# A change to a kernel

A Trainium2 kernel in Tile. Each change is traced through the code before it is run; then its result is given, and at the end why.

## The inputs

From the reference program:

~~~python
kernel_name = 'mk_sandwich_d1_jaxref_r4_06d1b7'
~~~

The reference program's inputs, by name, type and shape:

~~~text
L0_attn_x: float32 [8, 512, 256]
L0_attn_in_proj_w: float32 [1024, 256]
L0_attn_conv_w: float32 [512, 1, 4]
L0_attn_conv_b: float32 [512]
L0_attn_x_proj_w: float32 [33, 512]
L0_attn_dt_proj_w: float32 [512, 1]
L0_attn_dt_proj_b: float32 [512]
L0_attn_A_log: float32 [512, 16]
L0_attn_D: float32 [512]
L0_attn_out_proj_w: float32 [256, 512]
L0_ffn_Wq: float32 [16, 256, 64]
L0_ffn_Wk: float32 [16, 256, 64]
L0_ffn_Wv: float32 [16, 8, 256, 64]
L0_ffn_Wo: float32 [16, 8, 64, 256]
L0_ffn_Wsel_v: float32 [16, 8, 256]
L0_ffn_Wsel_o: float32 [16, 8, 256]
L0_ffn_ln1_g: float32 [256]
L0_ffn_ln1_b: float32 [256]
L0_ffn_ln2_g: float32 [256]
L0_ffn_ln2_b: float32 [256]
L0_ffn_W1: float32 [256, 1024]
L0_ffn_b1: float32 [1024]
L0_ffn_W2: float32 [1024, 256]
L0_ffn_b2: float32 [256]
~~~

## The kernel

This version passes the check below. Lines that stand in the diff are not repeated here, as marked.

~~~python
# ... lines 1 to 4 stand in the diff
from concourse import mybir
from concourse._compat import with_exitstack
from concourse.masks import make_identity
F32 = mybir.dt.float32
AF = mybir.ActivationFunctionType
ALU = mybir.AluOpType
AX = mybir.AxisListType
PSUM = bass.MemoryType.PSUM
P = 128
B, S, D = 8, 512, 256
ND = D // P
NT = S // P
DI, NS, KC = 512, 16, 4
NC = DI // P
NG = 2
H, HP, E, F = 16, 64, 8, 1024
NF = F // P
NROT, BASE = 32, 10000.0
EPS = 1e-5
# ... lines 24 to 79 stand in the diff
    tc: tile.TileContext,
    x: bass.AP,
    m_in: bass.AP,
    m_chan: bass.AP,
    m_x: bass.AP,
    m_dt: bass.AP,
    m_out: bass.AP,
    wqk: bass.AP,
    wv: bass.AP,
    wo: bass.AP,
    wsel: bass.AP,
    w1: bass.AP,
    b1: bass.AP,
    w2: bass.AP,
    rows: bass.AP,
    rope: bass.AP,
    turn: bass.AP,
    out: bass.AP,
):
    nc = tc.nc
    const = ctx.enter_context(tc.tile_pool(name="const", bufs=1))
# ... lines 101 to 112 stand in the diff
        pool = lambda name, bufs, **kw: ctx.enter_context(tc.tile_pool(name=name, bufs=bufs, **kw))
        const = pool("const1", 1)
        wpool = pool("weights", 2)
        seq = pool("seq", 2)
        big = pool("big", 7)
        half = pool("half", 5)
        work = pool("work", 2)
        one = pool("one", 1)
        step = pool("step", 2)
        small = pool("small1", 4)
        psum = pool("psum", 3, space=PSUM)
        psum_a = pool("psum_a", 1, space=PSUM)
        x1_d = [tc.dram_tile([P, NT, D], F32, name=f"x1_d_{b}") for b in range(B)]
        go_d = [tc.dram_tile([H * E, S], F32, name=f"go_d_{b}") for b in range(B)]
# ... lines 127 to 164 stand in the diff
        def to_features(to, frm, name):
            ps = banks(f"ps_tr_{name}")
            for c in range(ND):
                for t in range(NT):
                    nc.tensor.transpose(ps[:, c, bass.ts(t, P)], frm[:, t, bass.ts(c, P)], ident)
            nc.scalar.copy(to, ps)
        das = [const.tile([P, NG, S], F32, name=f"da_{i}") for i in range(2)]
        for da in das:
# ... lines 173 to 191 stand in the diff
                ps = banks(f"ps_in_{b}_{m}")
                for i in range(2):
                    for c in range(ND):
                        nc.tensor.matmul(
                            ps[:, i, :], lhsT=w[:, c, bass.ts(i, P)], rhs=xt[:, c, :],
                            start=(c == 0), stop=(c == ND - 1),
# ... lines 198 to 225 stand in the diff
                    px[: 2 * NS + 1, 0, :], lhsT=w_x[:, m, :], rhs=xc[:, m, :],
                    start=(m == 0), stop=(m == NC - 1),
                )
            pe(3.42)
            bcd = half.tile([2 * NS + 1, S], F32, tag="half", name=f"bcd_{b}")
            nc.scalar.copy(bcd, px[: 2 * NS + 1, 0, :])
            nc.sync.dma_start(out=bc_d[b], in_=bcd)
            row = half.tile([P, S], F32, tag="half", name=f"row_{b}")
            nc.sync.dma_start(
                out=row, in_=bc_d[b][2 * NS : 2 * NS + 1, :].to_broadcast([P, S])
            )
            yield 8.0
            dt = one.tile([P, NC, S], F32, tag="dt", name=f"dt_{b}")
            dtx = one.tile([P, NC, S], F32, tag="dtx", name=f"dtx_{b}")
            us, lns = [], []
            for m in range(0, NC, 2):
                u = big.tile([P, 2, S], F32, tag="big", name=f"u_{b}_{m}")
                for i in range(2):
                    v = dict(scale=w_dt[:, m + i : m + i + 1], bias=chan[:, m + i, DTB : DTB + 1])
                    nc.scalar.activation(u[:, i, :], row, AF.Abs, **v)
                    nc.scalar.activation(dt[:, m + i, :], row, AF.Relu, **v)
                    yield 1.4
                nc.scalar.activation(u, u, AF.Exp, scale=-1.0)
                us.append(u)
                yield 1.1
            for m in range(0, NC, 2):
                lns.append(big.tile([P, 2, S], F32, tag="big", name=f"ln_{b}_{m}"))
                nc.scalar.activation(lns[-1], us[m // 2], AF.Ln, bias=1.0)
            yield 2.5
            for m in range(0, NC, 2):
# ... lines 256 to 271 stand in the diff
                g, m = k // NC * NG, k % NC
                for j in range(NG):
                    nc.scalar.activation(
                        das[k % 2][:, j, 1:S], dt[:, m, 1:S], AF.Exp,
                        scale=decay[:, m, g + j : g + j + 1],
                    )
            def add(k, h, j):
                nc.gpsimd.dma_start(out=xc[:, k % NC, :], in_=h[:, j, :], accum_op=ALU.add)
            scanning.add(b)
            steps = NS // NG * NC
            decays(0)
            hs = {}
            for k in range(steps):
                g, m = k // NC * NG, k % NC
                if m == 0:
                    bt = step.tile([P, NG, S], F32, tag="bt", name=f"bt_{b}_{g}")
                    ct = step.tile([P, NG, S], F32, tag="ct", name=f"ct_{b}_{g}")
                    for to, r in ((bt, g), (ct, NS + g)):
                        nc.sync.dma_start(
                            out=to.rearrange("p n s -> p (n s)"),
                            in_=bc_d[b][r : r + NG, :].rearrange("n s -> (n s)").unsqueeze(0)
# ... lines 293 to 320 stand in the diff
                sz.append(big.tile([P, 2, S], F32, tag="big", name=f"sz_{b}_{m}"))
                nc.scalar.activation(sz[-1], ps, AF.Silu)
# ... lines 323 to 332 stand in the diff
                nc.sync.dma_start(out=w[-1], in_=m_out[:, m : m + 2, :])
            po = banks(f"ps_out_{b}").rearrange("p a (t d) -> p (a t) d", d=D)
            for t in range(NT):
                for m in range(NC):
                    nc.tensor.matmul(
                        po[:, t, :], lhsT=xc[:, m, bass.ts(t, P)], rhs=w[m // 2][:, m % 2, :],
                        start=(m == 0), stop=(m == NC - 1),
                    )
# ... lines 341 to 362 stand in the diff
            for t in range(NT):
                for c in range(ND):
                    nc.tensor.matmul(
                        ps[:, t // 2, bass.ts(t % 2, 2 * H * E)], lhsT=xt[:, c, bass.ts(t, P)],
# ... lines 367 to 420 stand in the diff
                    ps[:, 0, bass.ts(t, P)], gt[:, t].rearrange("p h e -> p (h e)"), ident
                )
            pe(0.6)
            go = half.tile([P, S], F32, tag="half", name=f"go_{b}")
            nc.scalar.copy(go, ps[:, 0, :])
            nc.sync.dma_start(out=go_d[b], in_=go)
            gated.add(b)
        class Pair:
            def __init__(self, b, pair):
                self.b, self.pair, self.id = b, pair, f"{b}_{pair}"
                self.xt, self.gv = state[b]
                self.p, self.og = {}, {}
            def project(self):
                w = wpool.tile([P, 2, ND, P], F32, tag="wqk", name=f"wqk_{self.id}")
                nc.sync.dma_start(out=w, in_=wqk_d[self.pair])
                ps = banks(f"ps_qk_{self.id}")
                for i in range(2):
                    for c in range(ND):
                        nc.tensor.matmul(
                            ps[:, i, :], lhsT=w[:, i, c, :], rhs=self.xt[:, c, :],
# ... lines 441 to 455 stand in the diff
                        nc.gpsimd.dma_start(
                            out=self.qk[to : to + NROT // 2].rearrange("p i s -> p (i s)"),
                            in_=self.sin[frm : frm + NROT // 2].rearrange("p i s -> p (i s)"),
                            accum_op=ALU.add,
                        )
            def scores(self, t):
                if t == 0:
                    self.pt = one.tile([P, 2, NT, S], F32, tag="pt", name=f"pt_{self.id}")
                ps = banks(f"ps_s_{self.id}_{t}")
                for j in range(2):
                    feats = slice(j * HP, j * HP + HP)
                    nc.tensor.matmul(
                        ps[:, j, :], lhsT=self.qk[feats, 0, bass.ts(t, P)], rhs=self.qk[feats, 1, :],
                        start=True, stop=True,
# ... lines 470 to 490 stand in the diff
                    for i in range(NT):
                        nc.tensor.transpose(
# ... lines 493 to 500 stand in the diff
                    self.v = one.tile([P, 2, NT, HP], F32, tag="v", name=f"v_{self.id}")
                j, t = k // 2, k % 2 * 2
                if t == 0:
                    self.wv = wpool.tile([P, ND, E * HP], F32, tag="wv", name=f"wv_{self.id}_{j}")
                    nc.sync.dma_start(out=self.wv, in_=wv[2 * self.pair + j])
                ps = banks(f"ps_v_{self.id}_{k}")
                for i in range(2):
                    for c in range(ND):
                        nc.tensor.matmul(
                            ps[:, i, :], lhsT=self.xt[:, c, bass.ts(t + i, P)],
# ... lines 511 to 519 stand in the diff
                nc.gpsimd.tensor_tensor(ve[:, :, 0:4], ve[:, :, 0:4], ve[:, :, 4:8], ALU.add)
                nc.gpsimd.tensor_tensor(ve[:, :, 0:2], ve[:, :, 0:2], ve[:, :, 2:4], ALU.add)
                nc.gpsimd.tensor_tensor(
                    self.v[:, j, t : t + 2, :], ve[:, :, 0], ve[:, :, 1], ALU.add
                )
            def attend(self):
                po = banks(f"ps_o_{self.id}")
                for t in range(NT):
                    for j in range(2):
                        nc.tensor.matmul(
                            po[j * HP : j * HP + HP, 0, :], lhsT=self.v[:, j, t, :],
                            rhs=self.pt[:, j, t, :], start=(t == 0), stop=(t == NT - 1),
                        )
                pe(4.4)
# ... lines 534 to 540 stand in the diff
                    r = (2 * self.pair + j) * E + 2 * q
                    nc.sync.dma_start(
                        out=gb[j * HP : j * HP + HP].rearrange("p e s -> p (e s)"),
                        in_=go_d[self.b][r : r + 2, :].rearrange("e s -> (e s)")
# ... lines 545 to 551 stand in the diff
                pa, q, i = sums[self.b], k // 2, k % 2
                if i == 0:
                    w = self.wo = wpool.tile(
                        [P, 2, D], F32, tag="wo", name=f"wo_{self.id}_{q}"
                    )
                    for j in range(2):
                        nc.sync.dma_start(
                            out=w[j * HP : j * HP + HP],
                            in_=wo[2 * self.pair + j][:, q, :].rearrange("(i p) d -> p i d", i=2),
                        )
                for c in range(ND):
                    nc.tensor.matmul(
                        pa[:, c, :], lhsT=self.wo[:, i, bass.ts(c, P)], rhs=self.og[q][:, i, :],
                        start=(self.pair == 0 and k == 0),
                        stop=(self.pair == H // 2 - 1 and k == E - 1),
# ... lines 567 to 578 stand in the diff
            ps = ps.rearrange("p a (t d) -> p (a t) d", d=D)
            for t in range(NT):
                for c in range(ND):
                    nc.tensor.transpose(ps[:, t, bass.ts(c, P)], acc[:, c, bass.ts(t, P)], ident)
# ... lines 583 to 603 stand in the diff
                hid = []
                for f in range(0, NF // 2, 2):
                    ps = banks(f"ps_f1_{b}_{k}_{f}")
                    h = big.tile([P, 2, S], F32, tag="big", name=f"hid_{b}_{k}_{f}")
                    for i in range(2):
                        at = k * NF // 2 + f + i
                        for c in range(ND):
                            nc.tensor.matmul(
                                ps[:, i, :], lhsT=w[:, c, bass.ts(f + i, P)], rhs=yt[:, c, :],
                                start=(c == 0), stop=(c == ND - 1),
                            )
                        pe(1.71)
                        nc.scalar.activation(
                            h[:, i, :], ps[:, i, :], AF.Relu, bias=b1_t[:, at : at + 1]
                        )
                    hid.append(h)
                    yield 6.0
                w = big.tile([P, NF // 2, D], F32, tag="big", name=f"w2_{b}_{k}")
                nc.sync.dma_start(out=w, in_=w2[:, k * NF // 2 : (k + 1) * NF // 2, :])
                ps = banks(f"ps_f2_{b}_{k}").rearrange("p a (t d) -> p (a t) d", d=D)
                for t in range(NT):
                    for f in range(NF // 2):
                        nc.tensor.matmul(
                            ps[:, t, :], lhsT=hid[f // 2][:, f % 2, bass.ts(t, P)], rhs=w[:, f, :],
                            start=(f == 0), stop=(f == NF // 2 - 1),
                        )
# ... lines 630 to 652 stand in the diff
                order_of.run(lambda: b in state)
                pairs[b, pair] = Pair(b, pair)
# ... lines 655 to 661 stand in the diff
                    if last:
                        last.add_output(part)
                elif isinstance(part, str):
                    {"v": n.values, "s": n.scores, "t": n.turn_over}[part[0]](int(part[1]))
                else:
                    part()
# ... lines 668 to 676 stand in the diff
            for b in range(B):
                for pair in range(H // 2):
# ... lines 679 to 685 stand in the diff
                    last = now
            order_of.run(lambda: 1 in last.og)
# ... lines 688 to 695 stand in the diff
    ang = inv[:, None] * np.arange(S, dtype=np.float32)[None, :]
    cos, sin = np.ones((HP, S), np.float32), np.zeros((HP, S), np.float32)
    cos[:NROT] = np.tile(np.cos(ang), (2, 1))
    sin[:NROT] = np.tile(np.sin(ang), (2, 1))
    rope = np.stack([np.tile(cos, (2, 1)), np.tile(sin, (2, 1))], 1)
    turn = np.zeros((P, P), np.float32)
    for h in range(2):
        for i in range(half):
            a, b = h * HP + i, h * HP + half + i
            turn[b, a] = -1.0
            turn[a, b] = 1.0
    return rope, turn
def _laid_out(np, v):
    v = {k: np.asarray(a) for k, a in v.items()}
    m = {k[len("L0_attn_"):]: a for k, a in v.items() if k.startswith("L0_attn_")}
    f = {k[len("L0_ffn_"):]: a for k, a in v.items() if k.startswith("L0_ffn_")}
    def blocks(a):
        return np.moveaxis(a.reshape(-1, P, *a.shape[1:]), 0, 1)
    chan = np.concatenate(
        [m["conv_w"][:, 0, :]] + [m[k][:, None] for k in ("conv_b", "dt_proj_b", "D")] + [m["A_log"]], 1
    )
    x_rows = np.concatenate([m["x_proj_w"][1:], m["x_proj_w"][:1]], 0)
    qk = np.stack([f["Wq"], f["Wk"]], 0).reshape(2, H // 2, 2, ND, P, HP)
    qk = qk.transpose(1, 4, 0, 3, 2, 5).reshape(H // 2, P, 2, ND, P)
    wv = f["Wv"].reshape(H, E, ND, P, HP).transpose(0, 3, 2, 1, 4).reshape(H, P, ND, E * HP)
    wo = f["Wo"].reshape(H, E // 2, P, D).transpose(0, 2, 1, 3)
    sel = np.stack([f["Wsel_v"], f["Wsel_o"]], 0).reshape(2 * H * E, D)
    rope, turn = _constants(np)
    return {
        "x": m["x"],
        "m_in": blocks(m["in_proj_w"].T),
        "m_chan": blocks(chan),
        "m_x": blocks(x_rows.T),
        "m_dt": m["dt_proj_w"].reshape(1, DI),
        "m_out": blocks(m["out_proj_w"].T),
        "wqk": qk,
        "wv": wv,
        "wo": wo,
        "wsel": blocks(sel.T),
        "w1": blocks(f["W1"]),
        "b1": blocks(f["b1"]),
        "w2": blocks(f["W2"]),
        "rows": np.concatenate([f[k] for k in ("ln1_g", "ln1_b", "ln2_g", "ln2_b", "b2")])[None],
        "rope": rope,
        "turn": turn,
    }
def kernel(**inputs):
    import numpy as np
    import concourse.bacc as bacc
    from concourse.bass_utils import run_bass_kernel_spmd
    nc = bacc.Bacc("TRN2", target_bir_lowering=False, num_devices=1)
    arrays, args = {}, []
    for name, a in _laid_out(np, inputs).items():
        a = np.ascontiguousarray(a)
        arrays[f"in_{name}_dram"] = a
        dt = mybir.dt.from_np(a.dtype)
        args.append(nc.dram_tensor(f"in_{name}_dram", a.shape, dt, kind="ExternalInput").ap())
    args.append(nc.dram_tensor("out_dram", (B, S, D), F32, kind="ExternalOutput").ap())
    with tile.TileContext(nc) as tc:
        kernel_body(tc, *args)
    r = run_bass_kernel_spmd(nc, [arrays], core_ids=[0])
    return r.results[0]["out_dram"]
~~~

## The check

Each version is built for the chip and then run in the instruction-level simulator with its race detector on. The run must end, and the outputs must be finite and agree with the reference within bounds. A version can fail by a data race, a semaphore race, a deadlock, NaN or inf, wrong values, a read of memory that it has not written, or a refusal by the build. The simulator fills memory that was never written with NaN and refuses most reads of bytes that still belong to an earlier tile. Tile gives a tile its slot at its first write; tiles of one tag take their slots in the order in which the code first writes them, while other ready work may be reordered; a deadlock over slots is found when the kernel is built. The race detector takes semaphore waits and drains, with what follows from them, as order. Queue order serves between TensorE's matmuls and transposes, except in the row-tile case below; on another engine it does not order a compute instruction's write after an earlier compute instruction's read, whatever the distance. It also counts as data races, when nothing orders them, two engines on one PSUM bank and 32-partition quadrant, reads included; two matmuls from different row tiles of one tiling mode into one bank and quadrant; and two Pool instructions in which different Q7 cores both read or both write the same 16 partitions, the cores being counted from each operand's start partition. A wait on an engine's compute instruction covers its earlier compute instructions. Most reads of SBUF or PSUM bytes last written under another tensor's name are refused, padding included.

## Change 1, to the kernel above

~~~diff
--- before.py
+++ after.py
@@ -1,4 +1,5 @@
 import heapq
+import math
 from contextlib import ExitStack
 import concourse.bass as bass
 import concourse.tile as tile
@@ -24,56 +25,83 @@
 X0 = 6.5
 S0 = 0.99849881774
 FAR = 1e30
-STEP, ALONE = 9.6, 4.8
+LEAST = 0.5
+NS_PER_COL = {"tensor_tensor_scan": 2.2, "reciprocal": 6.4, "bn_stats": 1.5}
 MANUAL = {mybir.EngineType.PE, mybir.EngineType.DVE, mybir.EngineType.Activation, mybir.EngineType.Pool}
 CW, CB, DTB, DD, AL = 0, 4, 5, 6, 7
 NCH = AL + NS
 class _Norm:
-    def __init__(self, nc, const, pool):
-        self.nc, self.pool = nc, pool
+    def __init__(self, nc, vector, const, pool):
+        self.nc, self.vector, self.pool = nc, vector, pool
         self.power = const.tile([P, NT], F32, name="minus_half")
         nc.gpsimd.memset(self.power, -0.5)
     def __call__(self, out, rows):
-        nc, n = self.nc, len(rows)
+        nc, vector, n = self.nc, self.vector, len(rows)
         st = self.pool.tile([P, n, 6], F32, tag="ln_st", name="ln_st")
         mv = self.pool.tile([P, n, 2], F32, tag="ln_mv", name="ln_mv")
         rs = self.pool.tile([P, n], F32, tag="ln_rs", name="ln_rs")
         for i, r in enumerate(rows):
-            nc.vector.bn_stats(st[:, i, :], r)
-            nc.vector.bn_aggr(mv[:, i, :], st[:, i, :])
-            yield 0.7
-        nc.vector.tensor_scalar(rs, mv[:, :, 1], EPS, None, ALU.add)
+            vector.bn_stats(st[:, i, :], r)
+            vector.bn_aggr(mv[:, i, :], st[:, i, :])
+            yield 0.0
+        vector.tensor_scalar(rs, mv[:, :, 1], EPS, None, ALU.add)
         nc.gpsimd.tensor_tensor(rs, rs, self.power[:, :n], ALU.pow)
-        yield 2.2
+        yield 1.5
         for i, r in enumerate(rows):
-            nc.vector.tensor_scalar(
+            vector.tensor_scalar(
                 out[:, i, :], r, mv[:, i, 0:1], rs[:, i : i + 1], ALU.subtract, ALU.mult
             )
-            yield 0.7
+            yield 0.1
 class _Order:
     def __init__(self):
-        self.now, self.n, self.queue = 0.0, 0, []
+        self.now, self.n, self.queue, self.rest = 0.0, 0, [], []
+        self.here, self.vec = 0.0, 0.0
     def pe(self, us):
         self.now += us
-    def at(self, time, do):
-        heapq.heappush(self.queue, (time, self.n, do))
+        self.here = self.now
+    def vector(self, us):
+        self.vec = max(self.vec, self.here) + us
+    def after(self, us, do):
+        heapq.heappush(self.queue, (self.here + us, self.n, do))
         self.n += 1
-    def after(self, us, do):
-        self.at(self.now + us, do)
-    def start(self, parts, us=0.0):
-        due = [self.now + us]
-        def go():
-            begin = self.now
-            wait = next(parts, None)
-            if wait is not None:
-                due[0] += wait + self.now - begin
-                self.at(due[0], go)
-        self.at(due[0], go)
+    def then(self, us, do):
+        heapq.heappush(self.queue, (max(self.here, self.vec) + us, self.n, do))
+        self.n += 1
+    def start(self, parts, rank, us=0.0):
+        self.rest.append([self.here + us, rank, parts])
+    def _part(self, r, at):
+        self.here, vec = at, self.vec
+        wait = next(r[2], None)
+        if wait is None:
+            self.rest.remove(r)
+        else:
+            r[0] = max(self.here, self.vec if self.vec > vec else 0.0) + wait
     def run(self, until=None):
-        while self.queue and (self.queue[0][0] <= self.now if until is None else not until()):
-            at, _, do = heapq.heappop(self.queue)
-            self.now = max(self.now, at)
-            do()
+        while until is None or not until():
+            due = self.queue[0][0] if self.queue else self.now + FAR
+            most = min(due, self.now)
+            ready = [r for r in self.rest if r[0] <= most]
+            if ready and self.vec <= most - LEAST:
+                r = min(ready, key=lambda r: r[1])
+                self._part(r, max(r[0], self.vec))
+            elif due <= self.now:
+                self.here = due
+                heapq.heappop(self.queue)[2]()
+            else:
+                self.here = self.now
+                if until is None:
+                    return
+                times = [max(r[0], self.vec + LEAST) for r in self.rest] + [due]
+                self.now = self.here = min(times)
+class _Vector:
+    def __init__(self, engine, order):
+        self.engine, self.order = engine, order
+    def __getattr__(self, name):
+        def traced(*args, **kw):
+            cols = max(math.prod(a.shape[1:]) for a in args if hasattr(a, "shape"))
+            self.order.vector(0.1 + NS_PER_COL.get(name, 1.13) * 1e-3 * cols)
+            return getattr(self.engine, name)(*args, **kw)
+        return traced
 @with_exitstack
 def kernel_body(
     ctx: ExitStack,
@@ -101,12 +129,14 @@
     small = ctx.enter_context(tc.tile_pool(name="small", bufs=3))
     ident = const.tile([P, P], F32, name="ident")
     make_identity(nc, ident)
-    norm = _Norm(nc, const, small)
+    order_of = _Order()
+    vector = _Vector(nc.vector, order_of)
+    norm = _Norm(nc, vector, const, small)
     args = (x, m_in, m_chan, m_x, m_dt, m_out, wqk, wv, wo, wsel, w1, b1, w2, rows, rope, turn)
-    _layers(tc, ident, norm, *args, out)
+    _layers(tc, ident, order_of, vector, norm, *args, out)
 def _layers(
-    tc, ident, norm, x, m_in, m_chan, m_x, m_dt, m_out, wqk, wv, wo, wsel, w1, b1, w2, rows, rope,
-    turn, out,
+    tc, ident, order_of, vector, norm, x, m_in, m_chan, m_x, m_dt, m_out, wqk, wv, wo, wsel, w1,
+    b1, w2, rows, rope, turn, out,
 ):
     nc = tc.nc
     with ExitStack() as ctx:
@@ -127,38 +157,42 @@
         bc_d = [tc.dram_tile([2 * NS + 1, S], F32, name=f"bc_d_{b}") for b in range(B)]
         wqk_d = [tc.dram_tile([P, 2, ND, P], F32, name=f"wqk_d_{i}") for i in range(H // 2)]
         chan = const.tile([P, NC, NCH], F32, name="chan")
-        nc.sync.dma_start(out=chan, in_=m_chan)
         w_x = const.tile([P, NC, 2 * NS + 1], F32, name="w_x")
-        nc.sync.dma_start(out=w_x, in_=m_x)
         w_dt = const.tile([P, NC], F32, name="w_dt")
-        nc.sync.dma_start(out=w_dt, in_=m_dt.rearrange("o (m p) -> p (o m)", p=P))
         decay = const.tile([P, NC, NS], F32, name="decay")
-        nc.scalar.activation(decay, chan[:, :, AL : AL + NS], AF.Exp)
-        nc.vector.tensor_scalar(decay, decay, -1.0, None, ALU.mult)
         w_sel = const.tile([P, ND, 2 * H * E], F32, name="w_sel")
-        nc.sync.dma_start(out=w_sel, in_=wsel)
         angle = const.tile([P, 2, 1, S], F32, name="angle")
-        nc.sync.dma_start(out=angle[:, :, 0, :], in_=rope)
-        half_turn = half.tile([P, P], F32, tag="half", name="half_turn")
-        nc.sync.dma_start(out=half_turn, in_=turn)
         sign = const.tile([P, 1], F32, name="sign")
-        nc.vector.tensor_reduce(sign, half_turn, AX.X, ALU.add)
-        nc.vector.tensor_scalar(angle[:, 1, 0, :], angle[:, 1, 0, :], sign, None, ALU.mult)
         b1_t = const.tile([P, NF], F32, name="b1_t")
-        nc.sync.dma_start(out=b1_t, in_=b1)
         rows_t = const.tile([P, 4, D], F32, name="rows_t")
-        nc.sync.dma_start(
-            out=rows_t.rearrange("p r d -> p (r d)"), in_=rows[:, : 4 * D].to_broadcast([P, 4 * D])
-        )
         g1, o1, g2, o2 = (rows_t[:, i : i + 1, :].to_broadcast([P, NT, D]) for i in range(4))
         order = const.tile([P, E], F32, name="order")
         for e in range(E):
             nc.gpsimd.memset(order[:, e : e + 1], float(E - e))
-        def scale_queries():
+        def first_constants():
+            nc.sync.dma_start(out=chan, in_=m_chan)
+            nc.sync.dma_start(out=w_x, in_=m_x)
+            nc.sync.dma_start(out=w_dt, in_=m_dt.rearrange("o (m p) -> p (o m)", p=P))
+            nc.scalar.activation(decay, chan[:, :, AL : AL + NS], AF.Exp)
+            nc.scalar.mul(decay, decay, -1.0)
+        def later_constants():
+            nc.sync.dma_start(out=w_sel, in_=wsel)
+            nc.sync.dma_start(out=angle[:, :, 0, :], in_=rope)
+            half_turn = half.tile([P, P], F32, tag="half", name="half_turn")
+            nc.sync.dma_start(out=half_turn, in_=turn)
+            nc.sync.dma_start(out=b1_t, in_=b1)
+            nc.sync.dma_start(
+                out=rows_t.rearrange("p r d -> p (r d)"),
+                in_=rows[:, : 4 * D].to_broadcast([P, 4 * D]),
+            )
+            yield 8.0
+            vector.tensor_reduce(sign, half_turn, AX.X, ALU.add)
+            vector.tensor_scalar(angle[:, 1, 0, :], angle[:, 1, 0, :], sign, None, ALU.mult)
             for i in range(H // 2):
                 w = wpool.tile([P, 2, ND, P], F32, tag="wqk", name=f"wqk_s_{i}")
                 nc.sync.dma_start(out=w, in_=wqk[i])
-                nc.vector.tensor_scalar(w[:, 0], w[:, 0], HP**-0.5, None, ALU.mult)
+                yield 6.0
+                nc.scalar.mul(w[:, 0], w[:, 0], HP**-0.5)
                 nc.sync.dma_start(out=wqk_d[i], in_=w)
         def banks(name):
             return psum.tile([P, 2, S], F32, tag="mm", name=name)
@@ -173,19 +207,17 @@
             nc.gpsimd.memset(da[:, :, 0:1], 0.0)
         n = NT * 2 * H
         state = {}
-        order_of = _Order()
-        pe, after = order_of.pe, order_of.after
+        pe, after, then = order_of.pe, order_of.after, order_of.then
         def mamba(b):
             xin = big.tile([P, NT, D], F32, tag="big", name=f"xin_{b}")
             nc.sync.dma_start(out=xin, in_=x[b].rearrange("(t p) d -> p t d", p=P))
             xn = big.tile([P, NT, D], F32, tag="big", name=f"xn_m_{b}")
-            step_us = STEP if b else ALONE
-            yield 0.1
+            yield 5.0
             yield from norm(xn, [xin[:, t, :] for t in range(NT)])
             xt = one.tile([P, ND, S], F32, tag="xt_m", name=f"xt_m_{b}")
             to_features(xt, xn, f"m_{b}")
             pe(1.05)
-            yield 1.5
+            yield 1.2
             def project(m):
                 w = wpool.tile([P, ND, 2 * P], F32, tag="w_m", name=f"w_in_{b}_{m}")
                 nc.sync.dma_start(out=w, in_=m_in[:, :, m * P : (m + 2) * P])
@@ -198,28 +230,31 @@
                         )
                 pe(3.42)
                 return ps
-            xc = one.tile([P, NC, S], F32, tag="xc", name=f"xc_{b}")
             raw = []
             for m in range(0, NC, 2):
                 ps = project(m)
                 raw.append(big.tile([P, 2, S], F32, tag="big", name=f"raw_{b}_{m}"))
                 nc.scalar.copy(raw[-1], ps)
-                yield 1.5
+                yield 1.2
+            while b and b - 1 not in through:
+                yield 1.0
+            xc = one.tile([P, NC, S], F32, tag="xc", name=f"xc_{b}")
             for m in range(NC):
                 src, to = raw[m // 2][:, m % 2, :], xc[:, m, :]
                 tap = lambda k: chan[:, m, CW + k : CW + k + 1]
-                nc.vector.tensor_scalar(
+                vector.tensor_scalar(
                     to, src, tap(KC - 1), chan[:, m, CB : CB + 1], ALU.mult, ALU.add
                 )
                 for k in range(KC - 1):
-                    yield 0.8
+                    yield 0.0
                     late = KC - 1 - k
-                    nc.vector.scalar_tensor_tensor(
+                    vector.scalar_tensor_tensor(
                         to[:, late:], src[:, : S - late], tap(k), to[:, late:], ALU.mult, ALU.add
                     )
-                yield 0.8
+                yield 0.0
+            yield 0.1
             nc.scalar.activation(xc, xc, AF.Silu)
-            yield 4.0
+            yield 3.5
             px = banks(f"ps_x_{b}")
             for m in range(NC):
                 nc.tensor.matmul(
@@ -256,16 +291,16 @@
                 two, u, ln = slice(m, m + 2), us[m // 2], lns[m // 2]
                 for i in range(2):
                     w = half.tile([P, S], F32, tag="half", name=f"w_{b}_{m + i}")
-                    nc.vector.tensor_scalar(w, u[:, i, :], 1.0, 1.0, ALU.add, ALU.subtract)
-                    yield 0.6
-                    nc.vector.tensor_tensor(u[:, i, :], u[:, i, :], w, ALU.subtract)
-                    yield 0.7
-                nc.vector.tensor_tensor(ln, ln, u, ALU.add)
-                yield 1.2
-                nc.vector.tensor_tensor(dt[:, two], dt[:, two], ln, ALU.add)
-                yield 1.2
-                nc.vector.tensor_tensor(dtx[:, two], dt[:, two], xc[:, two], ALU.mult)
-                yield 1.2
+                    vector.tensor_scalar(w, u[:, i, :], 1.0, 1.0, ALU.add, ALU.subtract)
+                    yield 0.0
+                    vector.tensor_tensor(u[:, i, :], u[:, i, :], w, ALU.subtract)
+                    yield 0.0
+                vector.tensor_tensor(ln, ln, u, ALU.add)
+                yield 0.0
+                vector.tensor_tensor(dt[:, two], dt[:, two], ln, ALU.add)
+                yield 0.0
+                vector.tensor_tensor(dtx[:, two], dt[:, two], xc[:, two], ALU.mult)
+                yield 0.1
                 for i in range(2):
                     nc.scalar.mul(xc[:, m + i, :], xc[:, m + i, :], chan[:, m + i, DD : DD + 1])
             def decays(k):
@@ -293,28 +328,30 @@
                             .to_broadcast([P, NG * S]),
                         )
                 h = hs[k] = step.tile([P, NG, S], F32, tag="h", bufs=4, name=f"h_{b}_{k}")
-                nc.vector.tensor_tensor(
+                vector.tensor_tensor(
                     h, bt, dtx[:, m : m + 1, :].to_broadcast([P, NG, S]), ALU.mult
                 )
                 if k:
                     add(k - 1, hs[k - 1], 0)
                 if k > 1:
                     add(k - 2, hs.pop(k - 2), 1)
-                yield step_us * 0.3
-                flat = h.rearrange("p n s -> p (n s)")
-                nc.vector.tensor_tensor_scan(
-                    flat, das[k % 2].rearrange("p n s -> p (n s)"), flat, 0.0, ALU.mult, ALU.add
-                )
                 if k + 1 < steps:
                     decays(k + 1)
-                yield step_us * 0.4
-                nc.vector.tensor_tensor(h, h, ct, ALU.mult)
-                yield step_us * 0.3
+                yield 0.0
+                flat = h.rearrange("p n s -> p (n s)")
+                vector.tensor_tensor_scan(
+                    flat, das[k % 2].rearrange("p n s -> p (n s)"), flat, 0.0, ALU.mult, ALU.add
+                )
+                yield 0.0
+                vector.tensor_tensor(h, h, ct, ALU.mult)
+                yield 0.0
             add(steps - 1, hs[steps - 1], 0)
             add(steps - 2, hs[steps - 2], 1)
             add(steps - 1, hs[steps - 1], 1)
             while b >= 2 and b - 2 not in finished:
-                yield 2.0
+                yield 1.0
+            if b + 1 < B:
+                order_of.start(mamba(b + 1), b + 1)
             sz = []
             for m in range(0, NC, 2):
                 ps = project(NC + m)
@@ -323,10 +360,11 @@
                 yield 1.5
             xin = big.tile([P, NT, D], F32, tag="big", name=f"xin_1_{b}")
             nc.sync.dma_start(out=xin, in_=x[b].rearrange("(t p) d -> p t d", p=P))
-            yield 3.0
+            yield 6.0
             for m in range(0, NC, 2):
-                nc.vector.tensor_tensor(xc[:, m : m + 2], xc[:, m : m + 2], sz[m // 2], ALU.mult)
-                yield 1.3
+                vector.tensor_tensor(xc[:, m : m + 2], xc[:, m : m + 2], sz[m // 2], ALU.mult)
+                yield 0.0
+            yield 0.1
             w = []
             for m in range(0, NC, 2):
                 w.append(wpool.tile([P, 2, D], F32, tag="w_m", name=f"w_out_{b}_{m}"))
@@ -341,22 +379,20 @@
                 pe(1.71)
                 if t == 1:
                     yield 0.0
-            if b + 1 < B:
-                order_of.start(mamba(b + 1), 1.0)
+            through.add(b)
             x1 = big.tile([P, NT, D], F32, tag="big", name=f"x1_{b}")
             nc.scalar.copy(x1, po)
             yield 1.2
             yield from norm(x1, [x1[:, t, :] for t in range(NT)])
-            nc.vector.tensor_tensor(x1, x1, xin, ALU.add)
+            vector.tensor_tensor(x1, x1, xin, ALU.add)
             nc.sync.dma_start(out=x1_d[b], in_=x1)
-            yield 1.3
+            yield 0.0
             xn = big.tile([P, NT, D], F32, tag="big", name=f"xn_{b}")
             yield from norm(xn, [x1[:, t, :] for t in range(NT)])
-            yield 0.5
             xt = seq.tile([P, ND, S], F32, tag="xt", name=f"xt_{b}")
             to_features(xt, xn, f"g_{b}")
             pe(1.05)
-            yield 2.0
+            yield 1.2
             key = big.tile([P, n, E], F32, tag="big", name=f"key_{b}")
             s = big.tile([P, n, E], F32, tag="big", name=f"s_{b}")
             ps = banks(f"ps_sel_{b}")
@@ -367,54 +403,56 @@
                         rhs=w_sel[:, c, :], start=(c == 0), stop=(c == ND - 1),
                     )
             pe(3.42)
+            yield 0.1
             flat = ps.rearrange("p a (n e) -> p (a n) e", e=E)
-            nc.vector.tensor_scalar(key, flat, X0, None, ALU.min)
+            vector.tensor_scalar(key, flat, X0, None, ALU.min)
             nc.scalar.activation(s, flat, AF.Exp, scale=-1.0)
-            yield 1.5
-            nc.vector.tensor_scalar(s, s, 1.0, None, ALU.add)
-            yield 1.2
+            yield 2.5
+            vector.tensor_scalar(s, s, 1.0, None, ALU.add)
+            yield 0.0
             gv = seq.tile([P, NT, H, E], F32, tag="gv", name=f"gv_{b}")
             gt = half.tile([P, NT, H, E], F32, tag="half", name=f"gt_{b}")
             which = "p (t g h) e -> p t g h e"
             for g, to in ((0, gv), (1, gt)):
                 mine = lambda tile: tile.rearrange(which, t=NT, g=2)[:, :, g]
                 sg, kg = mine(s), mine(key)
-                nc.vector.reciprocal(sg, sg)
-                yield 3.3
+                for t in range(NT):
+                    vector.reciprocal(sg[:, t], sg[:, t])
+                    yield 0.0
                 a = half.tile([P, NT, H, E], F32, tag="half", name=f"a_{b}_{g}")
-                nc.vector.tensor_scalar(a, sg, S0, 0.0, ALU.subtract, ALU.max)
-                yield 0.7
-                nc.vector.scalar_tensor_tensor(kg, a, 16.0, kg, ALU.mult, ALU.add)
-                yield 0.7
+                vector.tensor_scalar(a, sg, S0, 0.0, ALU.subtract, ALU.max)
+                yield 0.0
+                vector.scalar_tensor_tensor(kg, a, 16.0, kg, ALU.mult, ALU.add)
+                yield 0.0
                 for k in range(2):
                     hit = half.tile([P, NT, H, E], F32, tag="half", name=f"hit_{b}_{g}_{k}")
                     top = small.tile([P, NT, H], F32, tag="top", bufs=1, name=f"top_{b}_{g}_{k}")
                     wide = top.unsqueeze(3).to_broadcast([P, NT, H, E])
-                    nc.vector.tensor_reduce(top, kg, AX.X, ALU.max)
-                    yield 0.7
-                    nc.vector.tensor_tensor(hit, kg, wide, ALU.is_equal)
-                    yield 0.7
-                    nc.vector.tensor_tensor(
+                    vector.tensor_reduce(top, kg, AX.X, ALU.max)
+                    yield 0.0
+                    vector.tensor_tensor(hit, kg, wide, ALU.is_equal)
+                    yield 0.0
+                    vector.tensor_tensor(
                         hit, hit, order.unsqueeze(1).unsqueeze(1).to_broadcast([P, NT, H, E]),
                         ALU.mult,
                     )
-                    yield 0.7
-                    nc.vector.tensor_reduce(top, hit, AX.X, ALU.max)
-                    yield 0.7
-                    nc.vector.tensor_tensor(hit, hit, wide, ALU.is_equal)
-                    yield 0.7
+                    yield 0.0
+                    vector.tensor_reduce(top, hit, AX.X, ALU.max)
+                    yield 0.0
+                    vector.tensor_tensor(hit, hit, wide, ALU.is_equal)
+                    yield 0.0
                     if k == 0:
-                        nc.vector.scalar_tensor_tensor(kg, hit, -FAR, kg, ALU.mult, ALU.add)
-                        yield 0.7
-                        nc.vector.tensor_tensor(to, sg, hit, ALU.mult)
+                        vector.scalar_tensor_tensor(kg, hit, -FAR, kg, ALU.mult, ALU.add)
+                        yield 0.0
+                        vector.tensor_tensor(to, sg, hit, ALU.mult)
                     else:
-                        nc.vector.tensor_tensor(hit, sg, hit, ALU.mult)
-                        yield 0.7
-                        nc.vector.tensor_tensor(to, to, hit, ALU.add)
-                    yield 0.7
+                        vector.tensor_tensor(hit, sg, hit, ALU.mult)
+                        yield 0.0
+                        vector.tensor_tensor(to, to, hit, ALU.add)
+                    yield 0.0
                 if g == 0:
                     state[b] = xt, gv
-            yield 1.0
+            yield 0.1
             ps = banks(f"ps_go_{b}")
             for t in range(NT):
                 nc.tensor.transpose(
@@ -441,15 +479,17 @@
                             start=(c == 0), stop=(c == ND - 1),
                         )
                 pe(3.42)
+                after(0.05, lambda: self.turned(ps))
+            def turned(self, ps):
                 self.sin = work.tile([P, 2, S], F32, tag="p", name=f"sin_{self.id}")
-                nc.vector.tensor_tensor(
+                vector.tensor_tensor(
                     self.sin, ps, angle[:, 1].to_broadcast([P, 2, S]), ALU.mult
                 )
                 self.qk = one.tile([P, 2, S], F32, tag="qk", name=f"qk_{self.id}")
-                nc.vector.tensor_tensor(
+                vector.tensor_tensor(
                     self.qk, ps, angle[:, 0].to_broadcast([P, 2, S]), ALU.mult
                 )
-                after(2.6, self.rotate)
+                then(0.0, self.rotate)
             def rotate(self):
                 for j in range(0, P, HP):
                     for to, frm in ((j, j + NROT // 2), (j + NROT // 2, j)):
@@ -470,21 +510,23 @@
                     )
                 pe(1.13)
                 low = small.tile([P, 2], F32, tag="low", name=f"low_{self.id}_{t}")
-                nc.vector.tensor_reduce(low, ps, AX.X, ALU.max, negate=True)
                 p = self.p[t] = work.tile([P, 2, S], F32, tag="p", name=f"p_{self.id}_{t}")
                 total = small.tile([P, 2], F32, tag="total", name=f"total_{self.id}_{t}")
+                def lowest():
+                    vector.tensor_reduce(low, ps, AX.X, ALU.max, negate=True)
+                    then(0.0, exponentials)
                 def exponentials():
                     for j in range(2):
                         nc.scalar.activation(
                             p[:, j, :], ps[:, j, :], AF.Exp, bias=low[:, j : j + 1],
                             accum_out=total[:, j : j + 1],
                         )
+                    after(2.0, scaled)
                 def scaled():
-                    nc.vector.reciprocal(total, total)
+                    vector.reciprocal(total, total)
                     for j in range(2):
                         nc.scalar.mul(p[:, j, :], p[:, j, :], total[:, j : j + 1])
-                after(1.3, exponentials)
-                after(3.4, scaled)
+                after(0.05, lowest)
             def turn_over(self, t):
                 pp = banks(f"ps_pt_{self.id}_{t}")
                 for j in range(2):
@@ -493,8 +535,11 @@
                             pp[:, j, bass.ts(i, P)], self.p[t][:, j, bass.ts(i, P)], ident
                         )
                 pe(1.05)
-                nc.scalar.copy(
-                    self.pt[:, :, :, bass.ts(t, P)], pp.rearrange("p j (i q) -> p j i q", q=P)
+                after(
+                    0.05,
+                    lambda: nc.scalar.copy(
+                        self.pt[:, :, :, bass.ts(t, P)], pp.rearrange("p j (i q) -> p j i q", q=P)
+                    ),
                 )
             def values(self, k):
                 if k == 0:
@@ -511,9 +556,12 @@
                             rhs=self.wv[:, c, :], start=(c == 0), stop=(c == ND - 1),
                         )
                 pe(3.42)
+                after(0.05, lambda: self.weighted(k, ps))
+            def weighted(self, k, ps):
+                j, t = k // 2, k % 2 * 2
                 ve = work.tile([P, 2, E, HP], F32, tag="ve", name=f"ve_{self.id}_{k}")
                 gate = self.gv[:, t : t + 2, 2 * self.pair + j, :]
-                nc.vector.tensor_tensor(
+                vector.tensor_tensor(
                     ve, ps.rearrange("p a (e i) -> p a e i", i=HP),
                     gate.unsqueeze(3).to_broadcast([P, 2, E, HP]), ALU.mult,
                 )
@@ -534,7 +582,7 @@
                 self.o = one.tile([P, 1, S], F32, tag="o", name=f"o_{self.id}")
                 nc.scalar.copy(self.o, po[:, 0:1, :])
                 after(0.8, lambda: self.weigh(0))
-                after(2.0, lambda: self.weigh(1))
+                after(0.9, lambda: self.weigh(1))
             def weigh(self, q):
                 gb = wpool.tile([P, 2, S], F32, tag="gb", name=f"gb_{self.id}_{q}")
                 for j in range(2):
@@ -545,7 +593,7 @@
                         .unsqueeze(0).to_broadcast([HP, 2 * S]),
                     )
                 og = self.og[q] = work.tile([P, 2, S], F32, tag="og", name=f"og_{self.id}_{q}")
-                nc.vector.tensor_tensor(og, self.o.to_broadcast([P, 2, S]), gb, ALU.mult)
+                vector.tensor_tensor(og, self.o.to_broadcast([P, 2, S]), gb, ALU.mult)
             def add_output(self, k):
                 if self.pair == 0 and k == 0:
                     sums[self.b] = psum_a.tile([P, ND, S], F32, tag="sum", name=f"ps_a_{self.b}")
@@ -567,12 +615,12 @@
                     )
                 pe(1.71)
                 if i == 1 and q + 2 < E // 2:
-                    self.weigh(q + 2)
+                    after(0.05, lambda: self.weigh(q + 2))
         def feed_forward(b, pa):
             xt, _ = state.pop(b)
             acc = big.tile([P, ND, S], F32, tag="big", name=f"acc_{b}")
-            nc.vector.tensor_tensor(acc, xt, pa, ALU.add)
-            yield 2.0
+            vector.tensor_tensor(acc, xt, pa, ALU.add)
+            yield 0.1
             while b + 2 < B and b + 2 not in scanning:
                 yield 2.0
             ps = banks(f"ps_acc_{b}")
@@ -583,21 +631,19 @@
             pe(1.05)
             y = big.tile([P, NT, D], F32, tag="big", name=f"y_{b}")
             nc.scalar.copy(y, ps)
-            yield 2.0
-            slow = 2.0
-            for wait in norm(y, [y[:, t, :] for t in range(NT)]):
-                yield wait * slow
-            nc.vector.tensor_tensor(y, y, g1, ALU.mult)
-            yield 1.3 * slow
-            nc.vector.tensor_tensor(y, y, o1, ALU.add)
-            yield 1.3 * slow
+            yield 1.2
+            yield from norm(y, [y[:, t, :] for t in range(NT)])
+            vector.tensor_tensor(y, y, g1, ALU.mult)
+            yield 0.0
+            vector.tensor_tensor(y, y, o1, ALU.add)
+            yield 0.1
             yt = big.tile([P, ND, S], F32, tag="big", name=f"yt_{b}")
             to_features(yt, y, f"f_{b}")
             pe(1.05)
-            yield 2.0
+            yield 1.2
             b2 = half.tile([P, 1, D], F32, tag="half", name=f"b2_{b}")
             nc.sync.dma_start(out=b2[:, 0, :], in_=rows[:, 4 * D :].to_broadcast([P, D]))
-            nc.vector.tensor_tensor(y, y, b2.to_broadcast([P, NT, D]), ALU.add)
+            vector.tensor_tensor(y, y, b2.to_broadcast([P, NT, D]), ALU.add)
             for k in range(2):
                 w = big.tile([P, ND, F // 2], F32, tag="big", name=f"w1_{b}_{k}")
                 nc.sync.dma_start(out=w, in_=w1[:, :, k * F // 2 : (k + 1) * F // 2])
@@ -630,23 +676,22 @@
                     pe(1.71)
                     if t == 1:
                         yield 0.0
-                nc.vector.tensor_tensor(y, y, ps, ALU.add)
-                yield 6.0
+                yield 0.1
+                vector.tensor_tensor(y, y, ps, ALU.add)
+                yield 4.0
             z = big.tile([P, NT, D], F32, tag="big", name=f"z_{b}")
             x1 = big.tile([P, NT, D], F32, tag="big", name=f"x1_f_{b}")
             nc.sync.dma_start(out=x1, in_=x1_d[b])
-            for wait in norm(z, [y[:, t, :] for t in range(NT)]):
-                yield wait * slow
-            nc.vector.tensor_tensor(z, z, g2, ALU.mult)
-            yield 1.3 * slow
-            nc.vector.tensor_tensor(z, z, o2, ALU.add)
-            yield 1.3 * slow
-            for wait in norm(z, [z[:, t, :] for t in range(NT)]):
-                yield wait * slow
-            nc.vector.tensor_tensor(z, z, x1, ALU.add)
+            yield from norm(z, [y[:, t, :] for t in range(NT)])
+            vector.tensor_tensor(z, z, g2, ALU.mult)
+            yield 0.0
+            vector.tensor_tensor(z, z, o2, ALU.add)
+            yield 0.0
+            yield from norm(z, [z[:, t, :] for t in range(NT)])
+            vector.tensor_tensor(z, z, x1, ALU.add)
             nc.sync.dma_start(out=out[b].rearrange("(t p) d -> p t d", p=P), in_=z)
             finished.add(b)
-        sums, gated, scanning, finished = {}, set(), set(), set()
+        sums, gated, scanning, finished, through = {}, set(), set(), set(), set()
         def follow(b, pair):
             b, pair = (b, pair + 1) if pair + 1 < H // 2 else (b + 1, 0)
             if b < B:
@@ -655,7 +700,7 @@
                 pairs[b, pair].project()
         def ahead(n, following):
             for part in (
-                "v0", 0, 1, "s0", "v1", "s1", 2, 3, "t0", "s2", "v2", "t1", "s3", 4, 5, "v3", "t2",
+                "v0", "s0", 0, 1, "v1", "s1", 2, 3, "t0", "s2", "v2", "t1", "s3", 4, 5, "v3", "t2",
                 following, 6, "t3", 7,
             ):
                 if isinstance(part, int):
@@ -668,9 +713,11 @@
                 order_of.run()
         last = None
         with tc.manual_schedule(engines=MANUAL):
-            order_of.start(mamba(0))
+            first = mamba(0)
+            order_of.start(first, 0, next(first))
+            first_constants()
             order_of.run(lambda: 0 in scanning)
-            scale_queries()
+            order_of.start(later_constants(), B)
             order_of.run(lambda: 0 in state)
             pairs = {}
             follow(-1, H // 2 - 1)
@@ -679,7 +726,7 @@
                     now = pairs.pop((b, pair))
                     ahead(now, lambda: follow(b, pair))
                     if pair == 0 and b:
-                        order_of.start(feed_forward(b - 1, sums[b - 1]))
+                        order_of.start(feed_forward(b - 1, sums[b - 1]), -1)
                     order_of.run(lambda: b in gated)
                     now.attend()
                     order_of.run()
@@ -688,8 +735,8 @@
             for k in range(E):
                 last.add_output(k)
                 order_of.run()
-            order_of.start(feed_forward(B - 1, sums[B - 1]))
-            order_of.run(lambda: not order_of.queue)
+            order_of.start(feed_forward(B - 1, sums[B - 1]), -1)
+            order_of.run(lambda: not (order_of.queue or order_of.rest))
 def _constants(np):
     half = NROT // 2
     inv = np.float32(BASE) ** (-np.arange(half, dtype=np.float32) / np.float32(half))
~~~

### Trace

1. The diff, hunk by hunk.
 - Imports: `math`.
 - `STEP, ALONE` become `LEAST` and `NS_PER_COL`. `_Norm` takes a traced `vector`. `_Order` gains `rest`, `vec` and ranks. `_Vector` adds an estimated cost to `vec`.
 - `kernel_body` and `_layers`: new arguments for `_layers`, which `kernel_body` passes.
 - Constants: `chan`, `w_x`, `w_dt` and `decay` move to `first_constants`. `w_sel`, `angle`, `sign`, `b1_t`, `rows_t` and `wqk_d` move to the generator `later_constants` (tags `half`, `wqk`).
 - `mamba`: new waits; `xc` waits on `through`; `decays(k + 1)` moves ahead of the scan; `mamba(b+1)` starts earlier; the reciprocal is split by `t`.
 - `Pair`: DVE and ACT work is deferred through `after`/`then` (tags `p`, `qk`, `ve`, `og`, `gb`, PSUM `mm`).
 - `feed_forward`: waits changed, rank -1.
 - Driver: `later_constants` has rank `B`; part order `"v0", "s0", 0, 1`.

2. `first_constants`. `next(first)` issues only the `xin_0` load and returns 5.0. `chan` and the others are then written before any later part of `mamba(0)` reads them. `nc.scalar.mul(decay, decay, -1.0)` works in place in SBUF on ACT, which is legal, and Tile adds the waits. This closes.

3. `decays(k+1)` before scan k. It writes `das[(k+1) % 2]`, while scan k reads `das[k % 2]`. For k=0 the two are das_1 and das_0; for k=31 there is no call. Scan k-1, the last reader of `das[(k+1)%2]`, was traced one step earlier. Closed by the parity.

4. `big`, 7 slots. Is there a point with eight live tiles?
 - The tail of `mamba(b)` holds sz×2 and xin_1, and `mamba(b+1)` adds xin+xn or raw×2: 5.
 - After `through.add(b)`, key and s (2), u×2 and ln×2 (4) and acc_{b-1} (1) make 7.
 - `feed_forward(b-2)` is over before that tail, by `b - 2 not in finished`. On its own it holds y, yt, hid×2 and one weight: 5.
 
 The count reaches 7 and not 8.

5. PSUM and the closures. `project` ends with `after(0.05, lambda: self.turned(ps))`, where `ps` is local to the call. `values` passes `k, ps` in the same way. `weigh(q + 2)` captures a per-call `q`. Late binding does no harm here.

6. `xc`, one slot. xc_1 is first written after `through` holds 0, and that is added after the last matmul reading xc_0 is traced. This closes.

7. `_Order.run` when idle can set `now = vec + LEAST`, then needs `vec <= most - LEAST`. Rounding could make that false where the sum crosses a power of two. Whether it happens depends on exact low bits, so it stays a small unresolved possibility of a build that never ends.

8. `later_constants`. Who writes `wqk_d[i]` before `project` of pair i reads it? The old `scale_queries()` traced all eight stores before `order_of.run(lambda: 0 in state)`. Now each store sits in its own part of a generator, 6.0 apart, with rank 8, the lowest. The driver waits for `b in state`, not for this generator. In the printed lines `project` does `nc.sync.dma_start(out=w, in_=wqk_d[self.pair])` with no test that the store was traced.

9. When does rank 8 get a part? `r = min(ready, key=lambda r: r[1])` picks the lowest rank. A generator that yields 0.0 after a vector operation gets `r[0] = vec`. The gate `self.vec <= most - LEAST` then implies `r[0] <= most`, so that generator is ready whenever the gate is open. During any chain of `yield 0.0` (or 0.1, below LEAST), rank 8 never runs. The scan of `mamba(0)` is such a chain: 32 steps of about 4.9, some 156 units with no part for `later_constants`.

10. The first parts, with V as the end of scan 0. `project(NC)` moves `now` to about V+3.9. `mamba(1)` issues xin and yields 5, so part 1 runs and `w_sel` and `angle` are loaded. Near V+12 `mamba(1)` waits 1.2 and part 2 runs: `sign`, and the load of w 0. Near V+31, in the 1.5 wait of a norm, part 3 stores `wqk_d[0]`. So `w_sel` and `wqk_d[0]` come before their readers.

11. The next parts. From about V+31 `mamba(1)` runs its convolution, 16 operations of about 0.68 with `yield 0.0`. These fill the gaps of `mamba(0)`: norm 1.5, transposes and selection about 6, Exp 2.5. Then `mamba(0)` runs the gate chain for g=0 and g=1, each about 14.5 units, all `yield 0.0`. `state[0]` is set between them, at T0. Rank 8 gets at most a part or so before g=1 ends.

12. The window after g=1 opens some units after T0+25. `mamba(1)` still has 3.42 of matmul and waits 3.5, 8.0, 4×1.4, 2×1.1 and 2.5, about 25 units. At 6.0 per part that admits some four or five parts, so stores reach about `wqk_d[5]`. Then come the dtx chain and the scan of `mamba(1)`, again `yield 0.0`/0.1: rank 8 stops.

13. How long does it stop? Per pair the PE estimate is 3.42+4.52+4.2+13.68+4.4+13.68 ≈ 43.9, and the vector work about 18, which leaves 26 for the scan. 156/26 is about six pairs, about 264 units, to roughly T0+330. `project` of pair 6 is traced near T0+245 and of pair 7 near T0+290. The stores of the last tiles are still untraced then. Even `wqk_d[1]`, needed near T0+25, is close.

14. Does Tile cure this? Dependencies follow traced accesses. A load traced before the store becomes a read followed by a write, so the load takes DRAM bytes that nothing has written. The Trainium skill does not say anything that would supply those bytes. The check treats a read of never-written memory as a failure.

15. Weighing. Slots, parity, closures and early constants hold. The loss of the guarantee that all eight `wqk_d` stores are traced before the pairs is the fault, and the estimates put the last stores after their reads. The timing is approximate, which leaves room for a pass. The rounding loop of step 7 is a lesser possibility. The forecast is a read of an unwritten `wqk_d` tile.

Verdict before the run: it reads memory that it has not written, or goes out of bounds (chance of passing: 35 in 100).

### Result

The version produced NaN or inf.

~~~text
NonfiniteError: wqk_d_1_128 has 65536 nan elements, 100%
~~~

## Trying a fix

Step 8 found it: wqk_d_1 in the message is the tile of pair 1, 65536 elements being 128*2*2*128, all NaN because `project` loads it before rank `B` lets `later_constants` trace the store. The repair must trace every store earlier; a first rank also covers `w_sel`.

~~~diff
--- before.py
+++ after.py
@@ -718,5 +718,5 @@
             first_constants()
             order_of.run(lambda: 0 in scanning)
-            order_of.start(later_constants(), B)
+            order_of.start(later_constants(), -2)
             order_of.run(lambda: 0 in state)
             pairs = {}
~~~

With rank -2 the generator goes first whenever due. Its waits total 8 + 8*6 = 56; a delay below 3 in each of ten parts keeps it under about 86, within the scan's 156. All eight stores then precede `state[0]` and every `project`. Slots stay as before, since scan 0 takes no `half` tile and `wqk` has two slots. Shifted times could meet step 7's rounding or another hidden order; both seem small. Chance of passing: 86 in 100.

The patched version passed the check.

The run confirms that tracing the stores earlier removes the NaN; the patched version was not run on a chip. The patch cures the fault: every `wqk_d` store is now traced before `project` loads it. It gives up the lowest rank for `later_constants`, whose parts now go ahead of `mamba`. The order still rests on estimated times; a wait for the generator's end beside `0 in state` would make it explicit.

## Why change 1 failed

For conflicting accesses Tile can only keep the order in which they are traced: a load traced before the store of the same bytes of a DRAM tile is kept before it. The code and the result bear this rule out. Before the change, `scale_queries()` traced all eight stores before `state` was awaited. A chip would be harmed: the program loads query/key weights from DRAM not yet filled.

The trace in hindsight. Step 8 decided it, finding that the driver waits "for `b in state`, not for this generator"; steps 9 and 11 gave the starvation. The cause is right, but the failing read came earlier than the trace put it. Step 13's "The stores of the last tiles are still untraced then" and step 15's "the estimates put the last stores after their reads" place the failure at pairs 6 and 7; the message names the second tile, which step 13 called merely "close". The run shows neither whether those last stores are late as well nor step 12's reach of "about `wqk_d[5]`"; both remain estimates. The result settles step 7's doubt for the failing version: it built and ran, so its loop ended. The patched version keeps that same loop and passed. Pair 0's tile, cleared in step 10, is not the one named. The verdict's class, a read of unwritten memory, is not the reported one either: the simulator fills such memory with NaN, and the check reported the NaN.

To carry over. When straight-line setup that fills a tile is deferred into a scheduled generator, whatever its rank, check that every write is traced before the reads of the same tile that need it, starting with the earliest readers; a wait on another generator's flag does not by itself show it.
